# A change to a kernel

A Trainium2 kernel in raw Bass. Each change is traced through the code before it is run; then its result is given, and at the end why.

## The inputs

The reference program's inputs, by name, type and shape:

~~~text
x: float32 [3125, 128]
src: int32 [103125]
dst: int32 [103125]
edge_type_200: int32 [103125]
edge_weight: float32 [103125]
L0_gnn_W_self: float32 [128, 128]
L0_gnn_b_self: float32 [128]
L0_gnn_W_nb: float32 [128, 128]
L0_gnn_b_nb: float32 [128]
L0_gnn_gamma: float32 [128]
L0_gnn_beta: float32 [128]
L1_gnn_mlp_w1: float32 [256, 64]
L1_gnn_mlp_b1: float32 [64]
L1_gnn_mlp_w2: float32 [64, 1]
L1_gnn_mlp_b2: float32 [1]
L1_gnn_conv_w: float32 [128, 128]
L1_gnn_conv_b: float32 [128]
L2_gnn_rel_emb: float32 [200, 128]
L2_gnn_W_lin: float32 [128, 128]
L2_gnn_W_attn: float32 [1, 128]
~~~

## The kernel

This version passes the check below. Parts that the changes do not touch are left out, as marked.

~~~python
from contextlib import ExitStack
import concourse.bass as bass
from concourse import mybir
F32 = mybir.dt.float32
BF16 = mybir.dt.bfloat16
I32 = mybir.dt.int32
ALU = mybir.AluOpType
ACT = mybir.ActivationFunctionType
AX = mybir.AxisListType
P = 128
N = 3125
F = 128
HID = 64
NREL = 200
E = 103125
B = (N + P - 1) // P
SLOT = 64
NG = -(-B // 4)
PB = (B + 1) // 2
BE = 2 * PB
# ... lines 21 to 25 left out
GT = 16
GC = -(-(E + SLOT) // (P * GT))
EP = GC * P * GT
ST = EP // P
# ... lines 30 to 36 left out
def build(nc, x, src, dst, etype, eweight, w_self, b_self, w_nb, b_nb, gamma, beta,
          w1, b1, w2, b2, conv_w, conv_b, rel, w_lin_t, w_attn, out):
    ctx = ExitStack()
    with ctx:
        def sb(name, shape, dt=F32):
            return ctx.enter_context(nc.sbuf_tensor(name, shape, dt))
        def sem(name):
            return ctx.enter_context(nc.semaphore(name))
# ... lines 45 to 48 left out
        STR = sb("STR", [P, 2, 2, B, P])
        stream = STR[:].rearrange("p a q h d -> p (a q h d)")
        T1 = stream[:, 0:B * F].rearrange("p (b f) -> p b f", f=F)
        T2 = stream[:, B * F:2 * B * F].rearrange("p (b f) -> p b f", f=F)
        STC = stream[:, 0:B2 * P].bitcast(BF16).rearrange("p (a x d) -> p a x d", a=2, x=B2)
        TB3 = stream[:, B2 * P:B2 * P + 3 * B * F // 2].bitcast(BF16).rearrange("p (b w f) -> p b w f", w=3, f=F)
        inT = stream[:, 2 * B * F:2 * B * F + 4 * 4 * P].rearrange("p (a n) -> p a n", a=4)
        GB = [stream[:, i * SLOT * HID:(i + 1) * SLOT * HID] for i in range(2)]
        SB = [t.bitcast(BF16).rearrange("p (x d) -> p x d", d=P) for t in
              (stream[:, 2 * SLOT * HID:2 * SLOT * HID + B2 * P // 2], TB[:].rearrange("p b f -> p (b f)"))]
        aggf = AGG[:].rearrange("p b f -> p (b f)")
        QB = aggf[:, 0:B * HID].rearrange("p (b f) -> p b f", f=HID)
        BC = [stream[:, i * 1024:(i + 1) * 1024].bitcast(BF16) for i in range(4)]
        srcE = sb("srcE", [P, BE, SLOT], I32)
        typE = sb("typE", [P, BE, SLOT], I32)
        ewE = sb("ewE", [P, BE, SLOT])
        maskE = sb("maskE", [P, BE, SLOT])
# ... lines 66 to 78 left out
        free = 2 * SLOT * HID + B2 * P // 2
        PG = [t.rearrange("p (t f) -> p t f", f=HID) for t in
              (LO[2][:].rearrange("p a b -> p (a b)").bitcast(F32), LO[3][:].rearrange("p a b -> p (a b)").bitcast(F32),
               stream[:, free:free + GT * HID], aggf[:, B * HID:B * HID + GT * HID])]
# ... lines 83 to 87 left out
        slotI = sb("slotI", [P, SLOT])
# ... lines 89 to 93 left out
        w1_s = sb("w1_s", [F, 2 * HID])
# ... lines 95 to 97 left out
        bias1 = sb("bias1", [P, 2 * HID])
        biasc = sb("biasc", [P, F])
        gam_s = sb("gam_s", [P, F])
        bet_s = sb("bet_s", [P, F])
        wat_s = sb("wat_s", [P, F])
        w2_s = sb("w2_s", [P, HID])
        b2_s = sb("b2_s", [P, 1])
        rel_s = sb("rel_s", [P, 2, F])
        dstS = T2[:, 0:7, :].rearrange("p b f -> p (b f)")[:, 0:HTP].bitcast(I32)
        dnext = AGG[:, 0:7, :].rearrange("p b f -> p (b f)")[:, 0:HT].bitcast(I32)
        ddiff = AGG[:, 7:14, :].rearrange("p b f -> p (b f)")[:, 0:HT]
        dloI = T2[:, 7:14, :].rearrange("p b f -> p (b f)")[:, 0:HTP].bitcast(I32)
        dlo = T1[:, 0:4, :].rearrange("p b f -> p (b f)").bitcast(BF16)[:, 0:HTP]
        dhi = T1[:, 4:8, :].rearrange("p b f -> p (b f)").bitcast(BF16)[:, 0:HTP]
        tmpE = T1[:, 0:13, :].rearrange("p b f -> p (b f)").rearrange("p (b s) -> p b s", s=SLOT)
        tmpI = T2[:, 0:13, :].rearrange("p b f -> p (b f)").bitcast(I32).rearrange("p (b s) -> p b s", s=SLOT)
        bfE = T1[:, 13:20, :].rearrange("p b f -> p (b f)").bitcast(BF16)[:, 0:BE * SLOT].rearrange(
            "p (b s) -> p b s", s=SLOT)
        bfT = T2[:, 13:20, :].rearrange("p b f -> p (b f)").bitcast(BF16)[:, 0:BE * SLOT].rearrange(
            "p (b s) -> p b s", s=SLOT)
        deg = sb("deg", [P, BE])
        tot = sb("tot", [P, B])
        scn = sb("scn", [P, B])
        rowf = sb("rowf", [P, B])
        rowI = sb("rowI", [P, B], I32)
        c1 = sb("c1", [P, BE])
        c2 = sb("c2", [P, BE])
        c3 = sb("c3", [P, BE])
        c4 = sb("c4", [P, BE])
        flagI = sb("flagI", [1, 1], I32)
        bad = sb("bad", [P, 4])
        dinv = sb("dinv", [P, B])
        dis = sb("dis", [P, B])
        stab = sb("stab", [P, 3, B], BF16)
        rtab = sb("rtab", [P, 3, 2], BF16)
        rcol = sb("rcol", [P, 2])
        idxA = sb("idxA", [P, GC, GT], I32)
        idxS = [sb(f"idxS{i}", [P, GT], I32) for i in range(4)]
        idxB = [sb(f"idxB{i}", [P, 1], I32) for i in range(2)]
        zero_l = sb("zero_l", [1, P], BF16)[:]
        zero_r = sb("zero_r", [1, B], BF16)[:]
        bank = [ctx.enter_context(nc.psum_tensor(f"bank{i}", [P, 512], F32)) for i in range(8)]
        gsrc, gdst, gtyp = (t[:].bitcast(I32)[:, 0:ST] for t in (loT, hiT, thT))
        gdstF, gwF, gew = (t.bitcast(F32)[:, 0:ST] for t in (wT[0], wT[2], mT[:]))
        gadj = wT[1].bitcast(I32)[:, 0:ST]
        LOf = [LO[i][:].rearrange("p a b -> p (a b)").bitcast(F32) for i in range(4)]
        gA, gB, gM, gMx = (LOf[0][:, i * P:(i + 1) * P] for i in range(4))
        gG, gO = LOf[1][:, 0:AW], LOf[1][:, AW:2 * AW]
        gPQ = LOf[1][:, 2 * AW:2 * AW + 2 * HID]
        gLow = LOf[2][:, 0:P]
        gc = LOf[2][:, P:P + 16]
        gi = LOf[2][:, P + 16:P + 20].bitcast(I32)
        zeros = stream[:, 0:AR * AW // P]
        p_tab = nc.dram_tensor("p_tab", (B * P, HID), F32).ap()
        p_flat = nc.dram_tensor("p_flat", (EP, HID), F32).ap()
        lo_dram = nc.dram_tensor("lo_dram", (PB, P, P), BF16).ap()
        tl_dram = nc.dram_tensor("tl_dram", (PB, P, P), BF16).ap()
        q_tab = nc.dram_tensor("q_tab", (B * P, HID), F32).ap()
        tab = nc.dram_tensor("tab", (B * P, F), F32).ap()
        acc = nc.dram_tensor("acc", (AR, AW), F32).ap()
        seg = nc.dram_tensor("seg", (AR, 1), F32).ap()
        s_tab = nc.dram_tensor("s_tab", (B * P, 1), F32).ap()
        r_tab = nc.dram_tensor("r_tab", (2 * P, 1), F32).ap()
        strips = nc.dram_tensor("strips", (PB, P, B2 * P), BF16).ap()
        x_loaded = sem("x_loaded")
        dst_loaded = sem("dst_loaded")
        w_loaded = sem("w_loaded")
        idx_loaded = sem("idx_loaded")
        const_made = sem("const_made")
        dve_step = sem("dve_step")
        zeros_made = sem("zeros_made")
        hist_full = sem("hist_full")
        hist_used = sem("hist_used")
        hist_done = sem("hist_done")
        deg_ready = sem("deg_ready")
        prefix_done = sem("prefix_done")
        row_ready = sem("row_ready")
        src_rows = sem("src_rows")
        ew_rows = sem("ew_rows")
        typ_rows = sem("typ_rows")
        tin_ready = sem("tin_ready")
        tout_ready = sem("tout_ready")
        tout_used = sem("tout_used")
        lo_ready = sem("lo_ready")
        lo_stored = sem("lo_stored")
        col_ready = sem("col_ready")
        col_done = sem("col_done")
        lin_in = sem("lin_in")
        tp_ready = sem("tp_ready")
        inT_ready = sem("inT_ready")
        lin_ready = sem("lin_ready")
        lin_taken = sem("lin_taken")
        pass_in = sem("pass_in")
        hot_full = sem("hot_full")
        chunk_built = sem("chunk_built")
        chunk_saved = sem("chunk_saved")
        spmm_done = sem("spmm_done")
        agg_saved = sem("agg_saved")
        strip_put = [sem(f"strip_put{i}") for i in range(2)]
        strip_got = [sem(f"strip_got{i}") for i in range(2)]
        p_ready = sem("p_ready")
        p_stored = sem("p_stored")
        q_saved = sem("q_saved")
        idx_set = sem("idx_set")
        p_got = [sem(f"p_got{i}") for i in range(4)]
        p_put = [sem(f"p_put{i}") for i in range(4)]
        blk_got = [sem(f"blk_got{i}") for i in range(2)]
        blk_added = sem("blk_added")
        blk_gelu = sem("blk_gelu")
        blk_used = sem("blk_used")
# ... lines 208 to 219 left out
        g_pass_in = sem("g_pass_in")
        g_tab_set = sem("g_tab_set")
        g_sums = sem("g_sums")
        g_col = sem("g_col")
        g_col_set = sem("g_col_set")
        names = ["first"] + [f"wt{i}" for i in range(3)] + [f"pass{i}" for i in range(6)]
        tile_sems = {k: {x: sem(f"{k}_{x}") for x in
                         ("staged", "got", "row", "scaled", "summed", "ready", "added")} for k in names}
        final_ready = sem("final_ready")
        out_stored = sem("out_stored")
        block = ctx.enter_context(nc.Block())
        x_v = x.rearrange("(b p) f -> p b f", p=P)
        out_v = out.rearrange("(b p) f -> p b f", p=P)
        CHUNKS_BEFORE = [0, 2 * NCH, 3 * NCH, None, None]
        def choose(eng, rows, general):
            eng.wait_ge(flag_ready, 1)
            flag = eng.value_load(flagI[0:1, 0:1])
            with eng.If(flag == 1):
                rows()
            with eng.Else():
                general()
        @block.sync
        def _(sp):
            sp.dma_start(dstS[0:HP, 0:HT], dst[0:E, :].rearrange("(p t) o -> p (t o)", p=HP)).then_inc(dst_loaded, 16)
            sp.dma_start(dnext[0:HP, :], dst[1:E + 1, :].rearrange("(p t) o -> p (t o)", p=HP)).then_inc(dst_loaded, 16)
            sp.dma_start(X[:], x_v).then_inc(x_loaded, 16)
            for t, a in ((wself_s[:], w_self), (wnb_s[:], w_nb), (w1_s[:, 0:HID], w1[0:F, :]),
                         (w1_s[:, HID:2 * HID], w1[F:2 * F, :]), (conv_s[:], conv_w), (wlin_s[:], w_lin_t),
                         (bias0[:, 0, :], b_self.broadcast_to([P, F])), (bias0[:, 1, :], b_nb.broadcast_to([P, F])),
                         (bias1[:, HID:2 * HID], b1.broadcast_to([P, HID])), (biasc[:], conv_b.broadcast_to([P, F])),
                         (gam_s[:], gamma.broadcast_to([P, F])), (bet_s[:], beta.broadcast_to([P, F])),
                         (wat_s[:], w_attn.broadcast_to([P, F])), (w2_s[:], w2.broadcast_to([P, HID])),
                         (b2_s[:], b2.broadcast_to([P, 1])), (rel_s[:, 0, :], rel[0:P, :]),
                         (rel_s[0:NREL - P, 1, :], rel[P:NREL, :])):
                sp.dma_start(t, a).then_inc(w_loaded, 16)
            sp.dma_start(idxA[:], src[0:EP, 0:1].rearrange("(c p t) o -> p c (t o)", p=P, t=GT)).then_inc(idx_loaded, 16)
            def rows():
                sp.wait_ge(lo_ready, 1)
                sp.dma_start(lo_dram.rearrange("k d e -> d k e"), bfE.rearrange("p (k q) s -> p k (q s)", q=2)).then_inc(lo_stored, 16)
                sp.wait_ge(lo_ready, 2)
                sp.dma_start(tl_dram.rearrange("k d e -> d k e"), bfT.rearrange("p (k q) s -> p k (q s)", q=2)).then_inc(lo_stored, 16)
                sp.wait_ge(p_ready, 1)
                sp.dma_start(p_tab.rearrange("(b p) f -> p b f", p=P), T1[:, :, 0:HID]).then_inc(p_stored, 16)
                flat = p_flat.rearrange("(c p t) f -> c p (t f)", p=P, t=GT)
                def put(c, u, k):
                    sp.wait_ge(p_got[u], k)
                    sp.dma_start(flat[bass.ds(c, 1), :, :].rearrange("c p f -> p (c f)"),
                                 PG[u].rearrange("p t f -> p (t f)")).then_inc(p_put[u], 16)
                with sp.Fori(0, GC // 4) as i:
                    for u in range(4):
                        put(i * 4 + u, u, i * (16 * GT) + 16 * GT)
                for c in range(GC // 4 * 4, GC):
                    put(c, c % 4, 16 * GT * (c // 4 + 1))
                sp.wait_ge(s_ready, 1)
                lod = lo_dram.rearrange("k (c d) e -> (k c) (d e)", d=CW)
                tld = tl_dram.rearrange("k (c d) e -> (k c) (d e)", d=CW)
                def broadcast(c, u):
                    sp.dma_start(BC[2 * u], lod[bass.ds(c, 1), :].broadcast_to([P, CW * P])).then_inc(bc_got[2 * u], 16)
                    sp.dma_start(BC[2 * u + 1], tld[bass.ds(c, 1), :].broadcast_to([P, CW * P])).then_inc(bc_got[2 * u + 1], 16)
                for u in range(2):
                    broadcast(u, u)
                with sp.Fori(1, NCH // 2) as i:
                    for u in range(2):
                        sp.wait_ge(bc_hot, i * 2 + (u - 1))
                        broadcast(i * 2 + u, u)
                def fetch(g, k, par, first):
                    if not first:
                        sp.wait_ge(spmm_done, k + (g * PB - 1))
                    sp.dma_start(STC[:, par].rearrange("p x d -> p (x d)"),
                                 strips[bass.ds(k, 1)].rearrange("k p n -> p (k n)")).then_inc(strip_got[par], 16)
                sp.wait_ge(strip_put[0], 16 * (PB - PB // 2))
                sp.wait_ge(strip_put[1], 16 * (PB // 2))
                for g in (3, 4):
                    if g == 3:
                        sp.wait_ge(pass_in, g + 1)
                    else:
                        sp.wait_ge(spmm_done, g * PB)
                    fetch(g, 0, 0, True)
                    fetch(g, 1, 1, True)
                    with sp.Fori(1, PB // 2) as m:
                        fetch(g, m * 2, 0, False)
                        fetch(g, m * 2 + 1, 1, False)
                    fetch(g, PB - 1, 0, False)
            def general():
# ... lines 304 to 317 left out
                sp.dma_start(p_tab.rearrange("(b p) f -> p b f", p=P), T1[:, :, 0:HID]).then_inc(p_stored, 16)
                sp.dma_start(q_tab.rearrange("(b p) f -> p b f", p=P), T1[:, :, HID:2 * HID]).then_inc(p_stored, 16)
# ... lines 320 to 322 left out
                with nc.allow_non_contiguous_dma(reason="columns of the look-ups"):
                    sp.dma_start(s_tab.rearrange("(b p) o -> p (b o)", p=P), c3[:, 0:B]).then_inc(g_col_set, 16)
# ... lines 325 to 329 left out
            sp.wait_ge(final_ready, 1)
            sp.dma_start(out_v, T1).then_inc(out_stored, 16)
            sp.wait_ge(out_stored, 16)
        @block.gpsimd
        def _(pool):
            made = [0]
            def made_one(ins):
                made[0] += 1
                ins.then_inc(const_made, 1)
            made_one(pool.iota(T1[:, 8:24, :].rearrange("p b f -> p (b f)").bitcast(I32), [[1, P], [0, CW]], base=0, channel_multiplier=0))
            made_one(pool.iota(slotI[:].bitcast(I32), [[1, SLOT]], base=0, channel_multiplier=0))
            made_one(pool.iota(iotaP[:].bitcast(I32), [[0, 1]], base=0, channel_multiplier=1))
            made_one(pool.memset(ones[:], 1.0))
            pool.wait_ge(const_made, 4)
            made_one(pool.affine_select(out=ident[:], in_=ones[:], compare_op=ALU.is_equal, fill=0.0,
                                        base=0, pattern=[[-1, P]], channel_multiplier=1))
            made_one(pool.affine_select(out=upper[:], in_=ones[:], compare_op=ALU.is_gt, fill=0.0,
                                        base=0, pattern=[[1, P]], channel_multiplier=-1))
            def rows():
                pool.wait_ge(row_ready, 1)
                for arr, dstt, s in ((src, srcE, src_rows), (eweight, ewE, ew_rows), (etype, typE, typ_rows)):
                    for b in range(B):
                        pool.indirect_dma_start(out=dstt[:, b, :], out_offset=None, in_=arr,
                                                in_offset=bass.IndirectOffsetOnAxis(ap=rowI[:, b:b + 1], axis=0)).then_inc(s, 16)
                pool.wait_ge(idx_loaded, 16)
                pool.wait_ge(p_stored, 16)
                def gather(c, u, k, put):
                    if put is not None:
                        pool.wait_ge(p_put[u], put)
                    pool.tensor_copy(idxS[u][:], idxA[:, bass.ds(c, 1), :].rearrange("p c t -> p (c t)")).then_inc(idx_set, 1)
                    pool.wait_ge(idx_set, k)
                    pool.nop(nofuse=True)
                    for t in range(GT):
                        pool.indirect_dma_start(out=PG[u][:, t, :], out_offset=None, in_=p_tab,
                                                in_offset=bass.IndirectOffsetOnAxis(ap=idxS[u][:, t:t + 1], axis=0)).then_inc(p_got[u], 16)
                def slots(b, par, k, used, puts):
                    pool.tensor_copy(idxB[par][:], rowI[:, bass.ds(b, 1)]).then_inc(idx_set, 1)
                    pool.wait_ge(idx_set, k)
                    for u, n in puts:
                        pool.wait_ge(p_put[u], n)
                    if used is not None:
                        pool.wait_ge(blk_used, used)
# ... lines 372 to 394 stand in the diff
                def gather(o, t, i, s):
                    pool.indirect_dma_start(out=o, out_offset=None, in_=t,
                                            in_offset=bass.IndirectOffsetOnAxis(ap=gi[:, i:i + 1], axis=0)).then_inc(s, 16)
                pool.affine_select(out=gLow, in_=ones[:], compare_op=ALU.is_gt, fill=0.0,
                                   base=0, pattern=[[-1, P]], channel_multiplier=1).then_inc(g_low, 1)
                s = tile_sems["first"]
                pool.wait_ge(g_seg_set, 16)
                with pool.Fori(0, ST) as t:
                    pool.wait_ge(s["staged"], t + 1)
                    gate()
                    gather(gc[:, 0:1], seg, 0, s["got"])
                    pool.wait_ge(s["ready"], t + 1)
                    gate()
                    pool.indirect_dma_start(out=seg, out_offset=bass.IndirectOffsetOnAxis(ap=gi[:, 1:2], axis=0),
                                            in_=gc[:, 1:2], in_offset=None).then_inc(s["added"], 16)
                    pool.wait_ge(s["added"], t * 16 + 16)
                    gate()
                def weights(g, tables):
                    s = tile_sems[f"wt{g}"]
                    with pool.Fori(0, ST) as t:
                        pool.wait_ge(s["staged"], t + 1)
                        gate()
                        for o, tb, i in tables:
                            gather(o, tb, i, s["got"])
                def add_rows(g):
                    s = tile_sems[f"pass{g}"]
                    pool.wait_ge(g_tab_set, 32 * (g + 1))
                    with pool.Fori(0, ST) as t:
                        pool.wait_ge(s["staged"], t + 1)
                        gate()
                        gather(gG[:, 0:F], tab, 0, s["got"])
                        pool.wait_ge(s["ready"], t + 1)
                        gate()
# ... lines 428 to 434 left out
                weights(1, [(gPQ[:, 0:HID], p_tab, 0), (gPQ[:, HID:2 * HID], q_tab, 1)])
# ... lines 436 to 444 left out
        def _(act):
# ... lines 446 to 463 left out
            def mlp_and_strips():
                def half(k, par, q, stored, gelu=True):
                    if q == 0 and stored is not None:
                        act.wait_ge(strip_put[par], stored)
# ... lines 468 to 472 left out
                    if q == 1:
                        act.wait_ge(chunk_saved, k * CPB + (NCH + CPB))
                        act.dma_start(strips[bass.ds(k, 1)].rearrange("k p n -> p (k n)"),
                                      SB[par].rearrange("p x d -> p (x d)")).then_inc(strip_put[par], 16)
# ... lines 477 to 479 left out
                with act.Fori(1, PB // 2) as i:
# ... lines 481 to 485 left out
            def one_pass(g):
                c0, k0 = CHUNKS_BEFORE[g], g * PB
                def chunks(k, par, first):
                    for c in range(CPB):
                        if c == 0 and not first:
# ... lines 491 to 495 left out
                if g >= 3:
                    with act.Fori(0, PB // 2) as m:
# ... lines 498 to 506 left out
                with act.Fori(1, (PB - 1) // 2) as m:
# ... lines 508 to 535 left out
            def general():
# ... lines 537 to 545 left out
                with act.Fori(0, ST) as t:
                    act.wait_ge(s["row"], t + 1)
                    act.activation(gG[:, 0:HID], gPQ[:, 0:HID], ACT.Gelu).then_inc(s["scaled"], 1)
# ... lines 549 to 562 left out
        def _(pe):
            pe.wait_ge(const_made, 6)
            pe.wait_ge(zeros_made, 2)
            pe.matmul(bank[0][:, 0:B], zero_l, zero_r, start=True, stop=False, skip_group_check=True)
            with pe.Fori(0, HTP // CW // 4) as i:
# ... lines 568 to 618 left out
            def build_chunk(k, c, c0, parts, first):
                pe.wait_ge(hot_full, k * CPB + (c0 + c + 1))
                if not first:
# ... lines 622 to 628 left out
            def one_pass(g):
# ... lines 630 to 639 left out
                def product(k, par, first, some=range(B2)):
                    if some[0] == 0:
                        pe.wait_ge(chunk_saved, k * CPB + (c0 + CPB))
                        if not first:
# ... lines 644 to 648 left out
                def pair(k, par, first, before, first_sums):
                    for c in range(CPB):
                        build_chunk(k, c, c0, parts, first and c < 2)
                        if before:
                            product(k - 1, 1 - par, first_sums, range(B2 * c // CPB, B2 * (c + 1) // CPB))
                if g >= 3:
                    def hop(k, par, got, first):
                        pe.wait_ge(strip_got[par], got)
                        if not first:
# ... lines 658 to 664 left out
                    with pe.Fori(1, PB // 2) as m:
# ... lines 666 to 672 left out
                with pe.Fori(1, (PB - 1) // 2) as m:
# ... lines 674 to 676 left out
            def rows():
# ... lines 678 to 685 left out
                with pe.Fori(0, PB) as k:
# ... lines 687 to 692 left out
                def look_up(c, u, first):
                    pe.wait_ge(bc_hot, c + 1)
                    if not first:
# ... lines 696 to 704 left out
                with pe.Fori(1, NCH // 2) as i:
# ... lines 706 to 711 left out
            def general():
                s = tile_sems["first"]
                with pe.Fori(0, ST) as t:
# ... lines 715 to 717 left out
                def add_rows(g):
                    s = tile_sems[f"pass{g}"]
                    with pe.Fori(0, ST) as t:
# ... lines 721 to 739 left out
        def _(v):
# ... lines 741 to 747 left out
            def ts(o, a, s1, s2, op0, op1=ALU.bypass):
                link(v.tensor_scalar(o, a, s1, s2, op0, op1) if s2 is not None else v.tensor_scalar(o, a, s1, None, op0))
            def red(o, a, op):
                link(v.tensor_reduce(o, a, AX.X, op))
            def bcb(c):
                return c[:, :, None].broadcast_to([P, B, F])
            def row(r):
                return r[:, None, :].broadcast_to([P, B, F])
            cols = [0]
            def ask_column():
                cols[0] += 1
                v.wait_ge(col_done, cols[0])
            def rstd(scale, add):
                n[0] += 1
                v.tensor_scalar(c1[:, 0:B], c1[:, 0:B], scale, add, ALU.mult, ALU.add).then_inc(dve_step, 1)
                v.wait_ge(dve_step, n[1] + n[0])
                v.nop().then_inc(col_ready, 1)
                ask_column()
                link(v.reciprocal(c2[:, 0:B], c2[:, 0:B]))
            def ask(ins):
                link(ins)
                v.nop().then_inc(col_ready, 1)
                ask_column()
            def centred(o, i):
                red(c3[:, 0:B], i, ALU.add)
                ts(c3[:, 0:B], c3[:, 0:B], 1.0 / F, None, ALU.mult)
                tt(o, i, bcb(c3[:, 0:B]), ALU.subtract)
                tt(T2, o, o, ALU.mult)
                red(c1[:, 0:B], T2, ALU.add)
            def norm_in():
                centred(Hn[:], X[:])
                rstd(1.0 / F, LN_EPS)
                link(v.scalar_tensor_tensor(out=Hn[:], in0=Hn[:], scalar=0.0, in1=bcb(c2[:, 0:B]),
                                            op0=ALU.max, op1=ALU.mult))
            v.memset(zero_l, 0.0).then_inc(zeros_made, 1)
            v.memset(zero_r, 0.0).then_inc(zeros_made, 1)
            link(v.memset(dlo, -1.0))
            link(v.memset(dhi, -1.0))
            v.wait_ge(const_made, 3)
            link(v.tensor_copy(iotaLo[:].rearrange("p a b -> p (a b)"), T1[:, 8:24, :].rearrange("p b f -> p (b f)").bitcast(I32)))
            link(v.tensor_copy(slotI[:], slotI[:].bitcast(I32)))
            link(v.tensor_copy(iotaP[:], iotaP[:].bitcast(I32)))
            ts(halfB[:], iotaP[:], float(SLOT), float(B), ALU.is_ge, ALU.mult)
            link(v.tensor_copy(iotaHi[:], iotaLo[:, 0:VN, :]))
            ts(iotaHi[:, 0:B, :], iotaLo[:, 0:B, :], halfB[:, 0:1], None, ALU.add)
            v.wait_ge(dst_loaded, 32)
            link(v.memset(bad[:], 0.0))
            tt(ddiff[0:HP, :], dnext[0:HP, :], dstS[0:HP, 0:HT], ALU.subtract)
            red(bad[0:HP, 1:2], ddiff[0:HP, :], ALU.min)
            ts(bad[0:HP, 0:1], bad[0:HP, 1:2], 0.0, None, ALU.is_lt)
            ts(dloI[0:HP, 0:HT], dstS[0:HP, 0:HT], P - 1, None, ALU.bitwise_and)
            ts(dstS[0:HP, 0:HT], dstS[0:HP, 0:HT], 7, None, ALU.logical_shift_right)
            link(v.tensor_copy(dlo[0:HP, 0:HT], dloI[0:HP, 0:HT]))
            link(v.tensor_copy(dhi[0:HP, 0:HT], dstS[0:HP, 0:HT]))
            def hist(c, u, wait):
                if wait is not None:
                    v.wait_ge(hist_used, wait)
                v.tensor_tensor(LO[u][0:HP], dlo[0:HP, None, bass.ds(c * CW, CW)].broadcast_to([HP, P, CW]),
                                iotaLo[0:HP], ALU.is_equal)
                v.tensor_tensor(HH[u][0:HP], dhi[0:HP, None, bass.ds(c * CW, CW)].broadcast_to([HP, B, CW]),
                                iotaLo[0:HP, 0:B, :], ALU.is_equal).then_inc(hist_full, 1)
            for u in range(4):
                hist(u, u, None)
            with v.Fori(1, HTP // CW // 4) as i:
                for u in range(4):
                    hist(i * 4 + u, u, i * 4 + (u - 3))
            v.wait_ge(hist_done, 1)
            link(v.memset(deg[:], 0.0))
            v.tensor_copy(deg[:, 0:B], bank[0][:, 0:B]).then_inc(deg_ready, 1)
            v.wait_ge(deg_ready, 1)
            v.wait_ge(prefix_done, 1)
            link(v.tensor_copy(tot[:], bank[1][:, 32:32 + B]))
            link(v.tensor_tensor_scan(scn[:], tot[:], tot[:], 0.0, ALU.add, ALU.bypass))
            tt(scn[:], scn[:], tot[:], ALU.subtract)
            tt(rowf[:], scn[:], bank[1][:, 0:B], ALU.add)
# ... lines 823 to 829 stand in the diff
            n[0] += 1
            v.tensor_tensor(bad[:, 0:1], bad[:, 0:1], bad[:, 2:3], ALU.add).then_inc(dve_step, 1)
            v.wait_ge(dve_step, n[0])
            v.nop().then_inc(bad_ready, 1)
            v.wait_ge(bad_summed, 1)
            v.tensor_scalar(flagI[0:1, 0:1], bank[2][0:1, 0:1], 0.0, None, ALU.is_equal).then_inc(flag_ready, 1)
            tt(maskE[:], slotI[:, None, :].broadcast_to([P, BE, SLOT]), deg[:, :, None].broadcast_to([P, BE, SLOT]), ALU.is_lt)
            v.wait_ge(x_loaded, 16)
            norm_in()
            link(v.tensor_copy(TB[:], Hn[:]))
            turns = [0]
            def turned(fn):
                turns[0] += 1
                v.wait_ge(tout_ready, turns[0])
                for b4 in range(4):
                    w = min(512, PB * P - b4 * 512)
                    fn(slice(b4 * 512, b4 * 512 + w), bank[b4][:, 0:w])
                v.nop().then_inc(tout_used, 1)
            def turn_in():
                v.nop().then_inc(tin_ready, 1)
            def split3(cols, a):
                link(v.tensor_copy(wT[0][:, cols], a))
                tt(rT[:, cols], a, wT[0][:, cols], ALU.subtract)
                link(v.tensor_copy(wT[1][:, cols], rT[:, cols]))
                tt(rT[:, cols], rT[:, cols], wT[1][:, cols], ALU.subtract)
                link(v.tensor_copy(wT[2][:, cols], rT[:, cols]))
            def chunk(k, c, c0, first, weights, parts):
                at = bass.ds(k * P + c * CW, CW)
                u = c % 2
                if not first:
                    v.wait_ge(chunk_built, k * CPB + (c0 + c - 1))
                v.tensor_tensor(HM[u][:], hiT[:, None, at].broadcast_to([P, B2, CW]),
                                iotaLo[:, 0:B2, :], ALU.is_equal).then_inc(dve_step, 1)
                n[0] += 1
                v.tensor_tensor(LO[u][:], loT[:, None, at].broadcast_to([P, P, CW]), iotaLo[:], ALU.is_equal)
                v.wait_ge(dve_step, n[1] + n[0])
                v.tensor_tensor(HW[u][:, 0:parts], HM[u][:, None, :, :].broadcast_to([P, parts, B2, CW]),
                                weights[:, :, None, at].broadcast_to([P, parts, B2, CW]), ALU.mult).then_inc(hot_full, 1)
            def one_pass(g):
                v.nop().then_inc(pass_in, 1)
                if g < 3:
# ... lines 871 to 873 left out
                    with v.Fori(1, PB) as k:
# ... lines 875 to 881 left out
            def linear(o, bias):
                v.nop().then_inc(lin_in, 1)
                for g in range(NG):
# ... lines 885 to 887 left out
                    if bias is None:
                        i = v.tensor_copy(o[:, 4 * g:4 * g + m, :], got)
                    else:
                        i = v.tensor_tensor(o[:, 4 * g:4 * g + m, :], got, bias[:, None, :].broadcast_to([P, m, F]), ALU.add)
# ... lines 892 to 895 left out
            def l0_output():
                tt(A, A, bcb(c4[:, 0:B]), ALU.mult)
                tt(T2, A, A, ALU.mult)
# ... lines 899 to 901 left out
                ts(c2[:, 0:B], c2[:, 0:B], EPS, None, ALU.add)
                link(v.reciprocal(c2[:, 0:B], c2[:, 0:B]))
                tt(A, A, bcb(c2[:, 0:B]), ALU.mult)
# ... lines 905 to 907 left out
                ts(T1, T1, 0.5, None, ALU.mult)
                tt(T2, T1, T1, ALU.mult)
# ... lines 910 to 912 left out
                ts(c2[:, 0:B], c2[:, 0:B], EPS, None, ALU.add)
                link(v.reciprocal(c2[:, 0:B], c2[:, 0:B]))
                tt(T1, T1, bcb(c2[:, 0:B]), ALU.mult)
                centred(T1, T1)
                rstd(1.0 / F, LN_EPS)
                tt(T1, T1, bcb(c2[:, 0:B]), ALU.mult)
                tt(T1, T1, row(gam_s[:]), ALU.mult)
                tt(T1, T1, row(bet_s[:]), ALU.add)
                tt(X[:], X[:], T1, ALU.add)
            def l1_project():
                norm_in()
                link(v.memset(bias1[:, 0:HID], 0.0))
                linear(T1, bias1[:])
                v.nop().then_inc(p_ready, 1)
            def l1_output():
                tt(A, A, TB[:], ALU.add)
                tt(A, A, bcb(dinv[:]), ALU.mult)
                linear(T1, biasc[:])
                tt(X[:], X[:], T1, ALU.add)
            def l2_columns():
                norm_in()
                tt(T1, Hn[:], row(wat_s[:]), ALU.mult)
                red(c3[:, 0:B], T1, ALU.add)
                tt(T2[:, 0, :], rel_s[:, 0, :], wat_s[:], ALU.mult)
                red(rcol[:, 0:1], T2[:, 0, :], ALU.add)
                link(v.memset(rcol[:, 1:2], 0.0))
                tt(T2[0:NREL - P, 1, :], rel_s[0:NREL - P, 1, :], wat_s[0:NREL - P, :], ALU.mult)
# ... lines 940 to 943 left out
            def l3_input():
                norm_in()
                ts(c1[:, 0:B], deg[:, 0:B], 1.0, None, ALU.max)
# ... lines 947 to 949 left out
                ts(c3[:, 0:B], deg[:, 0:B], 1.0, None, ALU.min)
                tt(dis[:], c2[:, 0:B], c3[:, 0:B], ALU.mult)
                tt(TB[:], Hn[:], bcb(dis[:]), ALU.mult)
# ... lines 953 to 957 left out
            def l3_middle():
                tt(A, A, bcb(dis[:]), ALU.mult)
                tt(Hn[:], Hn[:], A, ALU.add)
                tt(TB[:], A, bcb(dis[:]), ALU.mult)
            def l3_output():
                tt(A, A, bcb(dis[:]), ALU.mult)
                tt(Hn[:], Hn[:], A, ALU.add)
                link(v.scalar_tensor_tensor(out=T1, in0=Hn[:], scalar=1.0 / 3.0, in1=X[:], op0=ALU.mult, op1=ALU.add))
                v.nop().then_inc(final_ready, 1)
            def rows():
                v.wait_ge(src_rows, 16 * B)
                link(v.memset(srcE[:, B:BE, :], 0))
                ts(tmpI, srcE[:], P - 1, None, ALU.bitwise_and)
# ... lines 971 to 975 left out
                ts(tmpI, srcE[:], 7, None, ALU.logical_shift_right)
# ... lines 977 to 983 left out
                ts(tmpI, typE[:], P - 1, None, ALU.bitwise_and)
# ... lines 985 to 989 left out
                ts(tmpE, maskE[:], 1.0, BIG, ALU.subtract, ALU.mult)
                tt(wE, ewE[:], maskE[:], ALU.mult)
                tt(wE, wE, tmpE, ALU.add)
                red(c1[:], wE, ALU.max)
                ask(v.tensor_tensor(wE, wE, c1[:, :, None].broadcast_to([P, BE, SLOT]), ALU.subtract))
                tt(wE, wE, maskE[:], ALU.mult)
                turn_in()
                red(c4[:], wE, ALU.add)
                ts(c4[:], c4[:], 1e-30, None, ALU.max)
# ... lines 999 to 1002 left out
                ts(tmpI, typE[:], 7, None, ALU.logical_shift_right)
                link(v.tensor_copy(tmpE, tmpI))
                turn_in()
                turned(lambda c, a: link(v.tensor_scalar(thT[:, c], a, float(B), None, ALU.add)))
                l1_project()
                link(v.tensor_copy(QB, T1[:, :, HID:2 * HID]))
# ... lines 1009 to 1011 left out
                def slots(par):
                    return GB[par].rearrange("p (s f) -> p s f", f=HID)
                def half(k, q, got, first):
                    for c in range(4 * q, 4 * q + 4):
                        chunk(k, c, NCH, False, mT[:, None, :], 1)
                    if got is not None:
                        v.wait_ge(blk_got[q], got)
                        v.tensor_tensor(slots(q), slots(q), QB[:, bass.ds(k * 2 + q, 1), :].broadcast_to([P, SLOT, HID]),
                                        ALU.add).then_inc(blk_added, 1)
                    if not first:
                        logits(k * 2 + (q - 1), 1 - q)
                def logits(b, par):
                    v.wait_ge(blk_gelu, b + 1)
                    link(v.tensor_tensor(slots(par), slots(par), w2_s[:, None, :].broadcast_to([P, SLOT, HID]), ALU.mult))
                    link(v.tensor_reduce(wE[:, bass.ds(b, 1), :].rearrange("p b s -> p (b s)"), slots(par), AX.X, ALU.add))
                    v.nop().then_inc(blk_used, 1)
                half(0, 0, 16, True)
                half(0, 1, 16, False)
                n0 = n[0]
                with v.Fori(1, PB - 1) as k:
                    n[1] = (k - 1) * (CPB + 4)
                    half(k, 0, k * 16 + 16, False)
                    half(k, 1, k * 16 + 16, False)
                    assert n[0] - n0 == CPB + 4
                n[1] = 0
                n[0] = n0 + (PB - 2) * (CPB + 4)
                half(PB - 1, 0, 16 * PB, False)
                for c in range(4, CPB):
                    chunk(PB - 1, c, NCH, False, mT[:, None, :], 1)
                logits(B - 1, 0)
                v.nop().then_inc(col_ready, 1)
                ask_column()
                tt(wE, wE, maskE[:], ALU.mult)
                turn_in()
                red(c1[:], wE, ALU.add)
                rstd(1.0, 1.0)
                link(v.tensor_copy(dinv[:], c2[:, 0:B]))
                tt(TB[:], Hn[:], bcb(dinv[:]), ALU.mult)
                turned(split3)
                one_pass(1)
                l1_output()
                l2_columns()
                for tab, col in ((stab, c3[:, 0:B]), (rtab, rcol[:])):
                    for k in range(3):
                        link(v.tensor_copy(tab[:, k, :], col))
                        if k < 2:
                            tt(col, col, tab[:, k, :], ALU.subtract)
                v.nop().then_inc(s_ready, 1)
                def hot(c, u, k, first):
                    for j in range(2):
                        v.wait_ge(bc_got[2 * u + j], k * 16)
                    if not first:
                        v.wait_ge(look_done, c - 1)
                    v.tensor_scalar(LS[2 * u], BC[2 * u], iotaP[:, 0:1], None, ALU.is_equal)
                    v.tensor_scalar(LS[2 * u + 1], BC[2 * u + 1], iotaP[:, 0:1], None, ALU.is_equal).then_inc(bc_hot, 1)
                def pick(c, u, at, step):
                    v.tensor_tensor(HM[u][:, 0:B, :], hiT[:, None, at].broadcast_to([P, B, CW]), iotaHi[:, 0:B, :], ALU.is_equal)
                    v.tensor_tensor(HM[u][:, B:VN, :], thT[:, None, at].broadcast_to([P, 2, CW]), iotaHi[:, B:VN, :],
                                    ALU.is_equal).then_inc(dve_step, 1)
                    v.wait_ge(dve_step, step + 1)
                    v.wait_ge(look_done, c + 1)
                    v.tensor_tensor(VP[:], bank[u][:, 0:CW * VN].rearrange("p (i h) -> p h i", h=VN), HM[u][:, 0:VN, :], ALU.mult).then_inc(dve_step, 1)
                    v.wait_ge(dve_step, step + 2)
                    v.tensor_reduce(rT[:, at], VP[:].rearrange("p h i -> p i h"), AX.X, ALU.add).then_inc(dve_step, 1)
                    v.wait_ge(dve_step, step + 3)
                    v.nop().then_inc(look_used, 1)
                hot(0, 0, 1, True)
                hot(1, 1, 1, True)
                pick(0, 0, bass.ds(0, CW), n[0])
                with v.Fori(1, NCH // 2) as i:
                    hot(i * 2, 0, i + 1, False)
                    pick(i * 2 - 1, 1, bass.ds(i * (2 * CW) - CW, CW), i * 6 + (n[0] - 3))
                    hot(i * 2 + 1, 1, i + 1, False)
# ... lines 1085 to 1089 left out
                tt(rT[:], rT[:], mT[:], ALU.mult)
# ... lines 1091 to 1105 left out
            def general():
                def tile_loop(steps, body):
                    n0 = n[0]
                    with v.Fori(0, ST) as t:
# ... lines 1110 to 1121 left out
                ts(gc[:, 5:6], iotaP[:], float(B * P), None, ALU.add)
                def first(t):
                    s = tile_sems["first"]
# ... lines 1125 to 1127 left out
                    link(v.tensor_copy(gA, gc[:, 2:3].broadcast_to([P, P])))
                    v.tensor_copy(gB, gc[:, 3:4].broadcast_to([P, P])).then_inc(s["staged"], 1)
                    v.wait_ge(s["row"], t + 1)
                    ts(gM, bank[0][:, 0:P], gc[:, 2:3], None, ALU.is_equal)
                    tt(gMx, gM, gLow, ALU.mult)
                    red(gc[:, 4:5], gMx, ALU.add)
                    ts(gc[:, 4:5], gc[:, 4:5], 0.0, None, ALU.is_equal)
                    tt(gc[:, 6:7], gc[:, 2:3], gc[:, 5:6], ALU.subtract)
                    tt(gc[:, 6:7], gc[:, 6:7], gc[:, 4:5], ALU.mult)
# ... lines 1137 to 1139 left out
                    tt(gMx, bank[1][:, 0:P], gM, ALU.mult)
                    ts(gM, gM, 1.0, BIG, ALU.subtract, ALU.mult)
# ... lines 1142 to 1146 left out
                tile_loop(17, first)
# ... lines 1148 to 1155 left out
                def add_rows(g):
# ... lines 1157 to 1160 left out
                    def tile(t):
# ... lines 1162 to 1165 left out
                        v.tensor_copy(gA, gc[:, 2:3].broadcast_to([P, P])).then_inc(s["staged"], 1)
                        v.wait_ge(s["row"], t + 1)
                        ts(gM, bank[0][:, 0:P], gc[:, 2:3], None, ALU.is_equal)
                        v.wait_ge(s["got"], t * 16 + 16)
                        link(v.tensor_scalar(gG[:, 0:F], gG[:, 0:F], gc[:, 3:4], None, ALU.mult))
# ... lines 1171 to 1177 left out
                ts(c4[:, 0:B], c1[:, 0:B], 1e-30, None, ALU.max)
# ... lines 1179 to 1182 left out
                def wt1(t):
# ... lines 1184 to 1187 left out
                    v.tensor_tensor(gPQ[:, 0:HID], gPQ[:, 0:HID], gPQ[:, HID:2 * HID], ALU.add).then_inc(s["row"], 1)
                    v.wait_ge(s["scaled"], t + 1)
                    tt(gG[:, 0:HID], gG[:, 0:HID], w2_s[:], ALU.mult)
                    red(at(gwF, t), gG[:, 0:HID], ALU.add)
# ... lines 1192 to 1197 left out
                tt(TB[:], Hn[:], bcb(dinv[:]), ALU.mult)
# ... lines 1199 to 1230 left out
def kernel(**inputs):
# ... lines 1232 to 1236 left out
    for k in ("src", "dst", "etype", "eweight"):
        a[k] = np.concatenate([a[k], np.full(EP - E, N if k == "dst" else 0, a[k].dtype)]).reshape(EP, 1)
# ... lines 1239 to 1248 left out
~~~

## The check

Each version is built for the chip and then run in the instruction-level simulator with its race detector on. The run must end, and the outputs must be finite and agree with the reference within bounds. A version can fail by a data race, a semaphore race, a deadlock, NaN or inf, wrong values, a read of memory that it has not written, or a refusal by the build. The simulator fills memory that was never written with NaN and refuses most reads of bytes that still belong to an earlier tile. The race detector takes semaphore waits and drains, with what follows from them, as order. Queue order serves between TensorE's matmuls and transposes, except in the row-tile case below; on another engine it does not order a compute instruction's write after an earlier compute instruction's read, whatever the distance. It also counts as data races, when nothing orders them, two engines on one PSUM bank and 32-partition quadrant, reads included; two matmuls from different row tiles of one tiling mode into one bank and quadrant; and two Pool instructions in which different Q7 cores both read or both write the same 16 partitions, the cores being counted from each operand's start partition. A wait on an engine's compute instruction covers its earlier compute instructions. Most reads of SBUF or PSUM bytes last written under another tensor's name are refused, padding included.

## Change 1, to the kernel above

~~~diff
--- before.py
+++ after.py
@@ -372,23 +372,26 @@
                     pool.nop(nofuse=True)
                     pool.indirect_dma_start(out=GB[par], out_offset=None, in_=p_flat,
                                             in_offset=bass.IndirectOffsetOnAxis(ap=idxB[par][:], axis=0)).then_inc(blk_got[par], 16)
-                def four(m, first):
-                    k = m * 6 + 3
-                    gather(m * 4 + 3, 3, k + 1, None if first else m * 16)
-                    gather(m * 4 + 4, 0, k + 2, m * 16 + 16)
+                def four(m, first, last=False):
+                    k = m * 6 + 4
+                    gather(m * 4 + 4, 0, k + 1, m * 16 + 16)
+                    gather(m * 4 + 5, 1, k + 2, m * 16 + 16)
                     slots(m * 2, 0, k + 3, None if first else m * 2 - 1,
-                          [(u, m * 16 + 16) for u in (0, 1, 2)])
-                    gather(m * 4 + 5, 1, k + 4, m * 16 + 16)
-                    gather(m * 4 + 6, 2, k + 5, m * 16 + 16)
-                    slots(m * 2 + 1, 1, k + 6, None if first else m * 2,
-                          [(3, m * 16 + 16), (0, m * 16 + 32)])
-                for u in range(3):
+                          [(u, m * 16 + 16) for u in range(4)])
+                    gather(m * 4 + 6, 2, k + 4, m * 16 + 16)
+                    if not last:
+                        gather(m * 4 + 7, 3, k + 5, m * 16 + 16)
+                    slots(m * 2 + 1, 1, k + (5 if last else 6), None if first else m * 2,
+                          [(u, m * 16 + 32) for u in (0, 1)])
+                for u in range(4):
                     gather(u, u, u + 1, None)
                 pool.wait_ge(q_saved, 1)
+                m4 = GC // 4 - 1
                 four(0, True)
-                with pool.Fori(1, GC // 4) as m:
+                with pool.Fori(1, m4) as m:
                     four(m, False)
-                slots(B - 1, 0, 6 * (GC // 4) + 4, B - 2, [(u, 16 * (GC // 4 + 1)) for u in range(3)] + [(3, 16 * (GC // 4))])
+                four(m4, False, True)
+                slots(B - 1, 0, 6 * m4 + 10, B - 2, [(u, 16 * (m4 + 2)) for u in range(3)])
             def general():
                 def gate():
                     pool.nop(nofuse=True)
@@ -823,7 +826,7 @@
             v.tensor_copy(rowI[:], rowf[:]).then_inc(row_ready, 1)
             red(bad[:, 2:3], deg[:, 0:B], ALU.max)
             ts(bad[:, 2:3], bad[:, 2:3], float(SLOT), None, ALU.is_gt)
-            ts(c3[:, 0:B], slotI[:, 0:B], 2.0 * P * GT, float(P * GT - SLOT), ALU.mult, ALU.add)
+            ts(c3[:, 0:B], slotI[:, 0:B], 2.0 * P * GT, float(2 * P * GT - SLOT), ALU.mult, ALU.add)
             tt(c3[:, 0:B], scn[:], c3[:, 0:B], ALU.is_gt)
             red(bad[:, 3:4], c3[:, 0:B], ALU.max)
             tt(bad[:, 2:3], bad[:, 2:3], bad[:, 3:4], ALU.add)
~~~

### Trace

1. The hunks in order.
 - `four` gains `last`. The base count goes from `m * 6 + 3` to `m * 6 + 4`, and the chunks from 4m+3..4m+6 to 4m+4..4m+7. This touches `idxS`, `PG`, `p_put`, `idx_set`, `idxB`, `GB` and `blk_got`.
 - The `puts` lists of both `slots` calls change.
 - The prologue gathers four chunks instead of three, so the gather into `PG[3]` now stands ahead of `pool.wait_ge(q_saved, 1)`.
 - The loop becomes `Fori(1, m4)` with m4 = GC//4 - 1, followed by a peeled `four(m4, False, True)`. The final `slots` has its counts rewritten with m4, their values unchanged, and drops u = 3.
 - On DVE the bound in `c3` goes from `P * GT - SLOT` to `2 * P * GT - SLOT`.

2. Constants: B = 25 and PB = 13. GC = ceil(103189/2048) = 51, so EP = 104448, GC//4 = 12 and m4 = 11.

3. Is each chunk gathered exactly once? The prologue takes 0..3. `four(0)` takes 4..7, `four(5)` takes 24..27, and `four(10)` takes 44..47. `four(11, last)` takes 48, 49 and 50, skipping `m * 4 + 7` = 51, which does not exist. That is 51 chunks in all. Each chunk c still goes to u = c % 4, as SP's `put(i * 4 + u, u, ...)` and `put(c, c % 4, ...)` expect.

4. Does `idx_set` count correctly? Each gather and each slots adds 1.
 - After the prologue it is 4. `four(0)` has k = 4: gathers at 5 and 6, slots 7, gathers 8 and 9, slots 10.
 - `four(1)` has k = 10, which continues the count. `four(5)` has k = 34: 35, 36, 37, 38, 39, 40.
 - `four(11)` has k = 70: gathers 71 and 72, slots 73, gather 74, slots k+5 = 75.
 - The final call waits for `6 * m4 + 10` = 76.
 All agree. Only Pool increments the semaphore, in order, with a wait after each copy, so no other increment can meet a wait.

5. Is a `PG` buffer overwritten before its store ends? `gather(m * 4 + 4, 0, ..., m * 16 + 16)` reuses the buffer of chunk 4m, which is store number m+1 of u = 0, or 16(m+1). Chunks 4m+5, 4m+6 and 4m+7 replace 4m+1, 4m+2 and 4m+3 with the same count. For m = 11 the wait is 192, the twelfth store, of chunks 44, 45 and 46. Each u has only one store in flight, because the next gather follows the wait, so partial increments of two DMAs cannot mix. The same wait protects `idxS[u]`: the store followed `p_got[u]`, so all 16 gathers that used those indices have ended.

6. Can SP and Pool block each other? SP's store of chunk 4i+u waits for i·256+256 on `p_got[u]`, which Pool reaches by issuing the gathers alone. The longest Pool waits are for stores whose gathers Pool has already issued: `slots(2m)` asks for chunks up to 4m+3, and `slots(2m+1)` for chunks 4m+4 and 4m+5, gathered at the top of the same `four`. The last call asks for 16·13 = 208 on u 0, 1 and 2, which are chunks 48, 49 and 50. SP's tail stores `put(48..50)` wait for 16·16·13 on `p_got`, which is met. No cycle appears.

7. Do the block reads of `p_flat` stay inside stored rows? `scn` is exclusive after `tt(scn[:], scn[:], tot[:], ALU.subtract)`.
 - With the new bound the rows path needs scn[b] ≤ 4096b + 4032 for every b.
 - Each partition of block b reads 64 rows from a start no later than scn[b+1]. The furthest row end is therefore 4096(b+1) + 4096.
 - For b = 2m that is 8192m + 8192, exactly chunks 0..4m+3. `[(u, m * 16 + 16) for u in range(4)]` waits for these.
 - For b = 2m+1 it is 8192m + 12288, exactly chunks 0..4m+5. u = 0 and 1 at 16m+32 are 4m+4 and 4m+5, and u = 2 and 3 were waited for at 16m+16 by the preceding `slots`.
 The bound and the waits moved together. The values are integers far under 2^24, so the comparison in fp32 is exact.

8. The final block, b = 24, may need every row. The new list drops u = 3. Its last chunk is 47, store number 12, or 192. `slots(22)` inside `four(11)` already waited for 11·16+16 = 192 on u = 3, so nothing is missing. A start of at most E = 103125 plus 64 stays below EP.

9. Does the changed bound change which branch runs? With even degrees, scn[b] is about 4224b. At b = 24 that is 101376: above the old 100288 and below the new 102336. The old bound would then have sent such data to `general`, and the new one to `rows`. The input is not printed, so whether the branch really switches cannot be settled. If it does, the rows path must be right by itself. Steps 3 to 8 show its changed part consistent, and `choose` still sends all engines through the same flag.

10. Is the early gather into `PG[3]` safe ahead of `q_saved`? `PG[3]` is `aggf[:, B * HID:B * HID + GT * HID]`, columns 1600..2623. `QB` is `aggf[:, 0:B * HID]`, columns 0..1599, written by DVE after `p_ready`. The bytes are disjoint.
 - Earlier DVE uses of AGG, such as `dnext`, `ddiff` and the layer 0 result, come before `v.nop().then_inc(p_ready, 1)`.
 - SP waits for `p_ready` and then stores `p_tab`. Pool waits for `p_stored` before any gather. AGG's earlier contents are thus finished with.
 - Lines 1009-1011 are left out, and nothing printed puts an access to columns 1600..2623 there.

11. Are the `GB` reads still behind `q_saved`? `GB[0]` covers stream columns 0..4095, over `T1`, which the `QB` copy reads. `slots(0, ...)` is only in `four(0, True)`, after `pool.wait_ge(q_saved, 1)`, and the `p_tab` store has ended too. That closes it.

12. Reuse of `GB` and `idxB`. `blk_used` is asked for 2m-1 and 2m, so blocks 2m-2 and 2m-1 are finished. At m = 11 the values are 21 and 22, and the last call asks for B-2 = 23, which is block 22. Between two `idxB[par]` copies Pool meets at least one later `idx_set` wait: after `slots(22)` come gather 50 at 74 and `slots(23)` at 75, before the copy for block 24. A wait on an engine's compute instruction covers its earlier compute instructions, so the earlier Pool instruction is covered.

13. After the blocks, DVE may reuse AGG. The last store from `PG[3]` was waited for before `slots(22)`, whose `blk_got` DVE awaits. Order holds.

14. Legality: `four(m4, False, True)` passes Python integers to `bass.ds`, as `four(0, True)` does. `ts` still has two immediates, 4096.0 and 4032.0. No tensor is added and no PSUM is touched by Pool.

15. Weighing: no fault was found. The riskiest new access is the `p_flat` read of block 2m with the wider bound, and `[(u, m * 16 + 16) for u in range(4)]` closes it. Next is the early `PG[3]` gather, closed by the column split and `p_stored`. What remains is the unprinted input, which may now take the rows path, and the omitted lines. The forecast is a pass.

Verdict before the run: it passes the check (chance of passing: 85 in 100).

### Result

The version failed with a data race.

~~~text
RaceCondition: Single-core race (core 0)
WRITE(idxB0) without proper synchronization with prior op READ(idxB0) that updates blk_got0 to 16, but this WRITE only waited on blk_got0 >= 0.
Prior Instruction I-844 :  PL DMACopy out=[dt.float32@STR_set:[[12800, 128], [1, 4096]]] in=[dt.float32@p_flat_set:[[64, 104448], [1, 64]], dt.int32@idxB0_set:[[1, 128], [1, 1]], R[Pool_last_index_842]] queue=qPoolDynamic mode=Copy oob_is_err=True cce_op=AluOpType.bypass single_packet=False ant_dge_precooked=False  update:S[blk_got0]+=16
Current Instruction I-1094 :  PL TensorCopy out=[dt.int32@idxB0_set:[[1, 128], [1, 1]]] in=[dt.int32@rowI_set:R[Pool_tmp_1099][[25, 128], [1, 1]]]  update:S[idx_set]++1
~~~

## Trying a fix

I-844 is the block 0 gather of `p_flat`: it reads `idxB0` and raises `blk_got0` to 16. I-1094 is the copy for a later even block in the loop, first block 2. Nothing before it orders that gather's end: `slots(1)` has `used` None, and the `p_put` waits reach only chunks 4 and 5, gathered earlier. The `blk_used` wait stands after the copy. Step 12 counted `idx_set` waits, which cover the Pool copies, not an issued DMA's reads. The old order was the same; likely the wider `c3` bound exposed it: at b = 24 even degrees give 101376, above 100288, so `general` ran. The copy must follow block b-2's gather. Moving the `blk_used` wait ahead supplies this for both `idxB` buffers and the final call, with no new count.

~~~diff
--- before.py
+++ after.py
@@ -364,10 +364,10 @@
                                                 in_offset=bass.IndirectOffsetOnAxis(ap=idxS[u][:, t:t + 1], axis=0)).then_inc(p_got[u], 16)
                 def slots(b, par, k, used, puts):
+                    if used is not None:
+                        pool.wait_ge(blk_used, used)
                     pool.tensor_copy(idxB[par][:], rowI[:, bass.ds(b, 1)]).then_inc(idx_set, 1)
                     pool.wait_ge(idx_set, k)
                     for u, n in puts:
                         pool.wait_ge(p_put[u], n)
-                    if used is not None:
-                        pool.wait_ge(blk_used, used)
                     pool.nop(nofuse=True)
                     pool.indirect_dma_start(out=GB[par], out_offset=None, in_=p_flat,
~~~

`blk_used` at 2m-1 or 2m means that DVE finished block b-2 after waiting for its `blk_got`, so each index copy now follows the old gather. The waits before each block gather are the same set, and the copy releases no other engine, so no new deadlock appears. The remaining risk is a second fault in the `rows` path, which the old bound may have kept from running, or in its left-out lines. A pass is more likely than not. Chance of passing: 72 in 100.

The patched version failed with a data race.

~~~text
RaceCondition: Single-core race (core 0)
WRITE(TB) without proper synchronization with prior op READ(TB) that updates strip_put1 to 96, but this WRITE only waited on strip_put1 >= 80. The prior op is SDMA packets on HWDGE queue of Activation (qActDynamicHW) engines 0,1,2,3,4,5,6,7,8,9,10,11,12,13,14,15 (#11 on engine 0).
Prior Instruction I-2128 : ACT DMACopy out=[dt.bfloat16@strips_set:R[Activation_tmp_2126][[6400, 128], [1, 6400]], R64[Activation_bcreg1_lo:Activation_bcreg1_hi]] in=[dt.bfloat16@TB_set:[[6400, 128], [1, 6400]], R64[Activation_bcreg1_lo:Activation_bcreg1_hi]] queue=qActDynamicHW mode=Copy oob_is_err=True cce_op=AluOpType.bypass single_packet=False ant_dge_precooked=True  update:S[strip_put1]+=16
[cut]
~~~

### A second try, on top of the first

The first fault is gone: the `idxB0` race does not return, and another one that it hid now shows. I-2128 is the ACT store of an odd strip from `SB[1]`, which lies over `TB`. With PB = 13 the odd strips are 1, 3, ..., 11, so `strip_put1` at 96 marks the sixth and last. The writer is cut off; 80 is what ACT likely awaited before it filled strip 11, and DVE inherits it through `col_done`. The first printed `TB` write after the strips is `tt(TB[:], Hn[:], bcb(dinv[:]), ALU.mult)`, without a wait for 96. `SB[0]` has the same gap: it begins at stream column 8192 and `inT` ends at 8447, which the linear in `l1_output` refills. DVE must therefore await both final counts, 112 and 96, before that write.

~~~diff
--- before.py
+++ after.py
@@ -1050,4 +1050,6 @@
                 rstd(1.0, 1.0)
                 link(v.tensor_copy(dinv[:], c2[:, 0:B]))
+                v.wait_ge(strip_put[0], 16 * (PB - PB // 2))
+                v.wait_ge(strip_put[1], 16 * (PB // 2))
                 tt(TB[:], Hn[:], bcb(dinv[:]), ALU.mult)
                 turned(split3)
~~~

The two counts are the ones that SP already awaits, seven and six stores of 16, so they are reached. The last strip needs only chunks that DVE issued before the last `logits`, so the waits should close no cycle. `TB` is then free, and `lin_in` likely carries the order to the `inT` writer. The main risk is another hidden race later in the `rows` path, in `one_pass(1)` or the later layers, whose lines are largely left out. Chance of passing: 66 in 100.

The patched version passed the check.

The pass confirms the first patch and an added DVE wait for the last odd strip's store. "DVE must therefore await both final counts" before that write goes too far: the last even strip's store does not read `TB`, and no run was made with the `strip_put[1]` wait alone. The message is cut before its current instruction, so that the writer is the printed `TB` line is inferred; the pass fits it. The `strip_put[0]` wait also places the `TB` write after the last even strip's store, which does not read `TB`; the change is kept whole. It was not run on a chip.

## Why change 1 failed

The deciding rule, from the first message, is that an indirect DMA's index read ends with that DMA's completion count. `blk_used` serves because DVE raises it for a block only after awaiting that block's `blk_got`.

The second rule is the same for a plain store: a rewrite of its source must be ordered after the store's read. The store's own full count gives that order, and it is what serves here. 80 vouches for five stores from `SB[1]`, not for the sixth.

Before the change neither place was protected: likely the old bound sent the data to `general`. The input is not printed, but a second race in unchanged code speaks for it.

The Trainium skill (DMA: Bandwidth & Descriptors) says that only the full increment means that all the data has landed. A store's data cannot land before it is read, so `TB` overwritten earlier could reach `strips` on a chip. When a chip reads the indices is not shown here, so harm from the `idxB` order is unclear.

The trace in hindsight. Step 12 went wrong. It quotes the `blk_used` values as proof that earlier blocks are finished, but that wait stands below the copy it should guard. It then falls back on "A wait on an engine's compute instruction covers its earlier compute instructions", which does not reach the completion of a DMA that Pool issued. Step 5 had applied the right test to `idxS`, through `p_got` and `p_put`.

Step 9 did the telling sum, 101376 between 100288 and 102336, yet only the changed part of `rows` was then tested. Such a switch called for checking the whole path, including the unchanged `slots` and the strip stores. Step 13 asked what DVE may reuse after the blocks, but only for AGG; the same question for `TB`, which is `SB[1]`, leads to the second race. Step 15's verdict falls with step 12; the patched version needed both repairs. The counts in steps 3 to 8 recount correctly.

To carry over. When a changed bound may send data down another branch, recheck that branch's unchanged code too. For each tile that a DMA reads, as indices or as source, find what orders the next write of the tile after that read. The plain proof is a wait, direct or inherited, on the DMA's own full completion count.
